# A change to a kernel

A Trainium2 kernel in Tile. Each change is traced through the code before it is run; then its result is given, and at the end why.

## The inputs

From the reference program:

~~~python
kernel_name = 'mk_hybrid_d2_jaxref_r8_9e3780'
~~~

The reference program's inputs, by name, type and shape:

~~~text
L0_attn_a_x: float32 [4, 256, 256]
L0_attn_a_Wk: float32 [256, 256]
L0_attn_a_bk: float32 [256]
L0_attn_a_Wv: float32 [256, 256]
L0_attn_a_bv: float32 [256]
L0_attn_a_Wr: float32 [256, 256]
L0_attn_a_br: float32 [256]
L0_attn_a_Wo: float32 [256, 256]
L0_attn_a_bo: float32 [256]
L0_attn_a_tmk: float32 [256]
L0_attn_a_tmv: float32 [256]
L0_attn_a_tmr: float32 [256]
L0_attn_a_u: float32 [256]
L0_attn_a_w: float32 [256]
L0_attn_b_in_proj_w: float32 [1160, 256]
L0_attn_b_conv_w: float32 [640, 4]
L0_attn_b_conv_b: float32 [640]
L0_attn_b_dt_bias: float32 [8]
L0_attn_b_A_log: float32 [8]
L0_attn_b_D: float32 [8]
L0_attn_b_norm_w: float32 [512]
L0_attn_b_out_proj_w: float32 [256, 512]
L0_ffn_wg: float32 [256, 8]
L0_ffn_W: float32 [8, 256, 256]
L0_ffn_b: float32 [8, 256]
L1_attn_a_Wq: float32 [256, 256]
L1_attn_a_Wk: float32 [256, 64]
L1_attn_a_Wv: float32 [256, 64]
L1_attn_a_Wo: float32 [256, 256]
L1_attn_a_bo: float32 [256]
L1_attn_b_Wq: float32 [256, 256]
L1_attn_b_Wkv: float32 [256, 128]
L1_attn_b_Wo: float32 [256, 256]
L1_attn_b_bo: float32 [256]
L1_ffn_router_w: float32 [32, 256]
L1_ffn_gate_w: float32 [32, 96, 256]
L1_ffn_up_w: float32 [32, 96, 256]
L1_ffn_down_w: float32 [32, 256, 96]
~~~

## The kernel

This version passes the check below. Parts that the changes do not touch are left out, as marked.

~~~python
import itertools
from contextlib import ExitStack
import concourse.bass as bass
import concourse.tile as tile
from concourse import mybir
from concourse.masks import make_identity
from concourse._compat import with_exitstack
from concourse.bass_types import dram_disjoint_views
F32 = mybir.dt.float32
I32 = mybir.dt.int32
U32 = mybir.dt.uint32
AF = mybir.ActivationFunctionType
ALU = mybir.AluOpType
AX = mybir.AxisListType
PSUM = bass.MemoryType.PSUM
P = 128
D = 256
NC = D // P
NG = 2
TG = 512
S = 256
NT = TG // P
E0 = 8
# ... lines 24 to 53 stand in the diff
e1d*3 e1b*4 e1a*4 e1b*4 e1a*4 e1b*4 e1a*4 e1b*4 e1a*4 b0n*14 b0a b0k*2 b0q*8 b0v*2 b0p*5 b0b*2
b0w*9 b0c b0f*7 b0p*10 b0b*2 b0w*5 b0c b0w*9 b0c b0f*7 b0p*10 b0b*2 b0w*5 b0c b0w*9 b0c b0f*7
b0p*5 b0b*2 b0w*9 b0c b0f*7 b1n*14 b1a b1k*2 b1q*8 b1v*2 b1p*5 b1b*2 b1w*9 b1c b1f*7 b1p*10 b1b*2
b1w*5 b1c b1w*9 b1c b1f*7 b1p*10 b1b*2 b1w*5 b1c b1w*9 b1c b1f*7 b1p*5 b1b*2 b1w*9 b1c b1f*7
# ... lines 58 to 69 stand in the diff
def follow(streams, order):
    for part in order.split():
        name, _, count = part.partition("*")
        for _ in range(int(count or 1)):
            next(streams[name])
    for name, stream in streams.items():
        assert next(stream, None) is None and stream.gi_frame is None, name
@with_exitstack
def two_blocks(ctx: ExitStack, tc: tile.TileContext, a: dict, out: bass.AP):
    nc = tc.nc
    const = ctx.enter_context(tc.tile_pool(name="const", bufs=1))
    small = ctx.enter_context(tc.tile_pool(name="small", bufs=3))
    com = ctx.enter_context(tc.tile_pool(name="com", bufs=2))
    ps = ctx.enter_context(tc.tile_pool(name="ps", bufs=1, space=PSUM))
# ... lines 84 to 86 left out
    def bank(tag, name):
        n = next(places, None) or next(turns[tag])
        return ps.tile([P, 512], F32, tag=f"bank{n}", name=name)
# ... lines 90 to 98 left out
    for g in range(NG):
        x.append(const.tile([P, NT, D], F32, tag=f"x{g}", name=f"x{g}"))
# ... lines 101 to 104 left out
    ident = const.tile([P, P], F32, tag="ident", name="ident")
    make_identity(nc, ident)
    neghalf = const.tile([P, NT], F32, tag="neghalf", name="neghalf")
    nc.gpsimd.memset(neghalf, -0.5)
    full = const.tile([P, 1], F32, tag="full", name="full")
    nc.vector.memset(full, 0.0)
    row = const.tile([P, 3 * D + 3 * NH], F32, tag="row", name="row")
    bo0, bo1a, bo1b = (row[:, i * D:(i + 1) * D] for i in range(3))
# ... lines 113 to 118 stand in the diff
        done.append(dram.tile([ROWS, D], F32, tag=f"done{g}", name=f"done{g}"))
        sent_to.append(dram_disjoint_views(sent[g], NT * TOPK))
        first_sent.append(dram.tile([E0 * CAP, D], F32, tag=f"fsent{g}", name=f"fsent{g}"))
        first_done.append(dram.tile([E0 * CAP, D], F32, tag=f"fdone{g}", name=f"fdone{g}"))
        first_to.append(dram_disjoint_views(first_sent[g], NT))
    def rsqrt(dst, src, n):
        nc.gpsimd.tensor_tensor(dst, src, neghalf[:, :n], ALU.pow)
    def project(dst, w, rhs, n=NC):
        for c in range(n):
            nc.tensor.matmul(dst, w(c), rhs(c), start=(c == 0), stop=(c == n - 1))
    def add_row(g, r):
        nc.gpsimd.tensor_tensor(
            x[g], x[g], r.unsqueeze(1).to_broadcast([P, NT, D]), ALU.add)
    streams, pools = {}, {}
    def run(generator):
        while True:
            try:
                next(generator)
            except StopIteration as e:
                return e.value
# ... lines 139 to 145 stand in the diff
        for t in range(NT):
            nc.vector.bn_stats(st[:, t, :], xg[:, t, :])
            nc.vector.bn_aggr(mv[:, t, :], st[:, t, :])
            yield
        var = small.tile([P, NT], F32, tag="var", name=f"var_{name}")
        nc.vector.tensor_scalar(var, mv[:, :, 1], 1e-5, None, ALU.add)
        rstd = small.tile([P, NT], F32, tag="rstd", name=f"rstd_{name}")
        rsqrt(rstd, var, NT)
        yield
# ... lines 155 to 161 stand in the diff
                                 bias=shift[:, t:t + 1], scale=rstd[:, t:t + 1])
            yield
        xnT = None if dst else com.tile([P, NC, TG], F32, tag="xnT", name=f"xnT_{name}")
        out.append(xnT)
        for c in range(NC):
            pt = mm_tile(f"pt_{name}_{c}")
            for t in range(NT):
                nc.tensor.transpose(
                    pt[:, t * P:(t + 1) * P], xn[:, t, c * P:(c + 1) * P], ident)
            yield
            if dst:
                nc.scalar.copy(dst(c), pt.rearrange("p (b s) -> p b s", b=2))
# ... lines 174 to 189 stand in the diff
        yield
        nc.vector.tensor_tensor(x[g][:, t, :], po[:, :D], x[g][:, t, :], ALU.add)
        yield
    def shift_mix(n, g, fix):
        wk, wv, wr, wo, tm, omt, bkuw, minus, neg2w, bv, br = fix
        kept_ = {}
        def new(n_, e):
            return pools["a0"].tile([P, 2, S], F32, tag=n_, name=f"{n_}_{g}_{e}")
        def flat(t):
            return t.rearrange("p b s -> p (b s)")
        def begin():
            pool = pools["a0"]
            xp = kept_["xp"] = pool.tile([P, NC, 2, S + 1], F32, tag="xp", name=f"xp_{g}")
            kept_["yT"] = pool.tile([P, NC, TG], F32, tag="yT", name=f"yT_{g}")
# ... lines 204 to 206 left out
        def bias():
# ... lines 208 to 222 left out
        def mixed(dst, w2, es):
            xp = kept_["xp"]
            dst = dst.rearrange("p (b s) -> p b s", b=2)
# ... lines 226 to 291 left out
    def first_ffn(n, name, g, fix, W, bias):
        wg, desc, base8, before, every, full = fix
        name = f"{name}_{g}"
        kept_, xe, xT = {}, {}, {}
        def new(n_, w=E0, k=NT):
            return small.tile([P, k, w], F32, tag=f"f0{n_}", name=f"{n_}_{name}", bufs=2)
        def route_():
# ... lines 299 to 326 left out
            pr = mm_tile(f"pr_{name}")
# ... lines 328 to 344 left out
            over = new("over", 1)
            nc.vector.tensor_scalar(over, rank, float(CAP), 1e6, ALU.is_ge, ALU.mult)
            nc.vector.tensor_tensor(over, over, slot, ALU.add)
            to = small.tile([P, NT], U32, tag="f0to", name=f"to_{name}", bufs=2)
# ... lines 349 to 355 left out
        def send():
            xn, to = kept_["xn"], kept_["to"]
            for t in range(NT):
                nc.gpsimd.indirect_dma_start(
                    out=first_to[g][t],
                    out_offset=bass.IndirectOffsetOnAxis(ap=to[:, t:t + 1], axis=0),
                    in_=xn[:, t, :], in_offset=None, bounds_check=E0 * CAP - 1,
                    oob_is_err=False)
                yield
        def weigh():
            back_ = small.tile([P, NT], U32, tag="f0bk", name=f"bk_{name}", bufs=2)
            nc.vector.tensor_scalar(
                back_, kept_["over"].rearrange("p t o -> p (t o)"), float(E0 * CAP - 1), None,
                ALU.min)
            ex = kept_["ex"]
            gate, pm = new("gate", 1), new("pm", 1)
            nc.vector.tensor_reduce(pm, ex, AX.X, ALU.max)
            nc.vector.tensor_reduce(gate, ex, AX.X, ALU.add)
            nc.vector.reciprocal(gate, gate)
# ... lines 375 to 388 stand in the diff
                        px[:, j * P:(j + 1) * P],
                        xe[q][:, j // NC, (j % NC) * P:(j % NC + 1) * P], ident)
                yield
                xT[q] = pools["f0"].tile([P, 2, NC, P], F32, tag="xT", name=f"xT_{name}_{q}")
# ... lines 393 to 411 stand in the diff
            for t in range(NT):
                yb = pools["f0"].tile([P, D], F32, tag="yb", name=f"yb_{name}_{t}", bufs=4)
                nc.gpsimd.indirect_dma_start(
                    out=yb, out_offset=None, in_=first_done[g],
                    in_offset=bass.IndirectOffsetOnAxis(ap=kept_["back"][:, t:t + 1], axis=0),
                    bounds_check=E0 * CAP - 1, oob_is_err=False)
                due.append(yb)
                yield
        def add():
            for t in range(NT):
                nc.vector.scalar_tensor_tensor(
                    x[g][:, t, :], due[t], kept_["gate"][:, t, :], x[g][:, t, :],
# ... lines 424 to 428 left out
    def state_space(n, g, fix):
        win, wout, cw, nw, m384, strict, negA = fix
        name = f"b0_{g}"
        held = []
        tiles = [(DI + j * P, P) for j in range(4)] + [(2 * DI, NS), (2 * DI + NS, NS)]
        hT, sg, kept_ = [None] * 6, [None] * NT, {}
        def norm():
            yield from norm_steps(g, name, held)
        def times():
            xnT = held[1]
# ... lines 439 to 649 left out
        held, kept_ = [], {}
# ... lines 651 to 794 left out
    def top_four(g, name, pool, xnT, rw):
# ... lines 796 to 801 left out
        nc.vector.tensor_reduce(mx, pl, AX.X, ALU.max)
        ex = pool.tile([P, NT, E1], F32, tag="f1ex", name=f"ex_{name}", bufs=1)
        nc.vector.tensor_tensor(ex, pl, mx.to_broadcast([P, NT, E1]), ALU.subtract)
# ... lines 805 to 807 left out
        m8 = pool.tile([P, NT, 8], F32, tag="f1m8", name=f"m8_{name}")
        i8 = pool.tile([P, NT, 8], U32, tag="f1i8", name=f"i8_{name}")
        for t in range(NT):
            nc.vector.max(m8[:, t, :], ex[:, t, :])
            nc.vector.max_index(i8[:, t, :], m8[:, t, :], ex[:, t, :])
        f8 = pool.tile([P, NT, 8], F32, tag="f1f8", name=f"f8_{name}")
# ... lines 814 to 829 stand in the diff
                f8[:, :, :TOPK].unsqueeze(3).to_broadcast([P, NT, TOPK, E1]), ALU.is_equal)
            yield
            chosen = pool.tile([P, NT, E1], F32, tag="f1ch", name=f"ch_{name}", bufs=1)
            nc.vector.tensor_reduce(
                chosen, sel.rearrange("p t j e -> p t e j"), AX.X, ALU.add)
            upto = pool.tile([P, NT, E1], F32, tag="f1up", name=f"up_{name}", bufs=1)
# ... lines 836 to 840 left out
            pr = mm_tile(f"pr_{name}")
            nc.tensor.matmul(pr[:, E1:(NT + 1) * E1], ones, upto.rearrange("p t e -> p (t e)"),
# ... lines 843 to 855 left out
            nc.vector.scalar_tensor_tensor(
                slot, f8[:, :, :TOPK], float(CAP), rank, ALU.mult, ALU.add)
            over = pool.tile([P, NT, TOPK], F32, tag="f1ov", name=f"ov_{name}")
            nc.vector.tensor_scalar(over, rank, float(CAP), 1e6, ALU.is_ge, ALU.mult)
            nc.vector.tensor_tensor(over, over, slot, ALU.add)
            to = pool.tile([P, NT, TOPK], U32, tag="f1to", name=f"to_{name}")
            nc.vector.tensor_copy(to, over)
            kept_.update(xn=xn, m8=m8, over=over, to=to)
            yield
            most = pool.tile([P, 1], F32, tag="f1most", name=f"most_{name}")
            nc.vector.tensor_reduce(most, pr[:, NT * E1:(NT + 1) * E1], AX.X, ALU.max)
            nc.vector.tensor_tensor(full, full, most, ALU.max)
            yield
        def send():
            xn, to = kept_["xn"], kept_["to"]
# ... lines 871 to 877 stand in the diff
                    yield
# ... lines 879 to 898 stand in the diff
                for k in range(2):
                    for c in range(NC):
                        j = k * NC + c
                        nc.tensor.transpose(
                            px[:, j * P:(j + 1) * P], xe[q][:, k, c * P:(c + 1) * P], ident)
                yield
                xT[q] = pools["act"].tile([P, 2, NC, P], F32, tag="xT", name=f"xT_{name}_{q}")
                nc.scalar.copy(xT[q].rearrange("p k c t -> p (k c t)"), px)
                yield
        def gate():
            gu = made["gu"]
# ... lines 910 to 918 stand in the diff
                yield
                nc.vector.tensor_tensor(h[q], h[q], pgu[:, :, I1:], ALU.mult)
                yield
        def turn_back():
            for q in range(pairs):
# ... lines 924 to 927 left out
                hT[q] = pools["act"].tile([I1, 2, P], F32, tag="hT", name=f"hT_{name}_{q}")
                nc.vector.tensor_copy(hT[q].rearrange("p k t -> p (k t)"), ph[:, :2 * P])
                yield
        def down():
            dw = made["dw"]
# ... lines 933 to 958 stand in the diff
                for j in range(TOPK):
                    nc.vector.scalar_tensor_tensor(
                        x[g][:, t, :], due[t, j], kept_["wt"][:, t, j:j + 1], x[g][:, t, :],
                        ALU.mult, ALU.add)
                    yield
# ... lines 964 to 969 stand in the diff
        held = []
        run(norm_steps(g, name, held))
        xnT = held[1]
        def new(n, w=E0):
            return small.tile([P, NT, w], F32, tag=f"f0{n}", name=f"{n}_{name}", bufs=2)
        pl = mm_tile(f"pl_{name}")[:, :NT * E0].rearrange("p (t e) -> p t e", e=E0)
        for t in range(NT):
            project(pl[:, t, :], lambda c: xnT[:, c, t * P:(t + 1) * P], lambda c: wg[:, c, :])
        mx, ls, ex, sm, pm, key, km, comb = (
            new("mx", 1), new("ls"), new("ex"), new("gate", 1), new("pm", 1), new("key"),
            new("km", 1), new("oh"))
        nc.vector.tensor_reduce(mx, pl, AX.X, ALU.max)
        nc.vector.tensor_tensor(ls, pl, mx.to_broadcast([P, NT, E0]), ALU.subtract)
        nc.scalar.activation(ex, ls, AF.Exp)
        nc.vector.tensor_reduce(sm, ex, AX.X, ALU.add)
        nc.vector.tensor_reduce(pm, ex, AX.X, ALU.max)
        nc.vector.reciprocal(sm, sm)
        nc.vector.tensor_tensor(pm, pm, sm, ALU.mult)
        nc.vector.scalar_tensor_tensor(
            key, ls, 0.0, desc.unsqueeze(1).to_broadcast([P, NT, E0]), ALU.is_ge, ALU.mult)
# ... lines 990 to 1007 stand in the diff
                        x[g][:, t, :], ye[:, h, :], comb[:, t, e:e + 1], x[g][:, t, :],
                        ALU.mult, ALU.add)
    def all_second(name, g, rw, iota, gu, dw):
        pool, name = pools["act"], f"{name}_{g}"
        held = []
        run(norm_steps(g, name, held))
        xnT = held[1]
        ex, _, f8 = run(top_four(g, name, pool, xnT, rw))
        wt = pool.tile([P, NT, E1], F32, tag="f1wa", name=f"wa_{name}", bufs=1)
        for t in range(NT):
            nc.vector.tensor_scalar(wt[:, t, :], iota, f8[:, t, 0:1], None, ALU.is_equal)
            for j in range(1, TOPK):
# ... lines 1020 to 1022 left out
        sm = pool.tile([P, NT, 1], F32, tag="f1sm", name=f"sm_{name}")
# ... lines 1024 to 1031 left out
            h = pool.tile([P, TG], F32, tag="xe", name=f"h_{name}_{e}", bufs=3)[:I1]
# ... lines 1033 to 1042 left out
    def open_pool(name, bufs, side="left"):
        n = times_open[name] = times_open.get(name, 0) + 1
        stages[name] = ExitStack()
        pools[name] = stages[name].enter_context(
            tc.tile_pool(name=f"{name}_{n}", bufs=bufs, side=side))
# ... lines 1048 to 1051 left out
    made = {}
    def first_block():
        w0 = open_pool("w0", 1, "right")
        open_pool("f0", 2, "right")
        wa0 = open_pool("wa0", 1)
        open_pool("a0", 2)
        def of(pool, name, *shape):
            return pool.tile(list(shape), F32, tag=name, name=f"{name}_{times_open['w0']}")
        vec = of(wa0, "vec", P, NC, 8)
        wk, wv, wr, wo = (of(wa0, n, P, NC, D) for n in ("wk", "wv", "wr", "wo"))
        omt = of(wa0, "omt", P, NC, 3)
        wk1, wv1 = (of(wa0, n, P, NC, D) for n in ("wk1", "wv1"))
        bkuw, minus, neg2w = (of(wa0, n, P, NC) for n in ("bkuw", "minus", "neg2w"))
# ... lines 1065 to 1071 stand in the diff
        m384, strict = of(w0, "m384", P, S + P), of(w0, "strict", P, P)
        negA = of(w0, "negA", P, NH)
        def load_a():
            nc.scalar.dma_start(vec, a["vec"])
            yield
# ... lines 1077 to 1086 left out
        def share(i, whole, part):
            for t, by in ((part, tm), (whole, omt)):
                for c in range(NC):
                    nc.scalar.activation(t[:, c, :], whole[:, c, :], AF.Copy, scale=by[:, c, i:i + 1])
                    yield
        def load_f():
            nc.sync.dma_start(wg, a["L0f_wg"])
            yield
            nc.gpsimd.memset(nil, 0.0)
# ... lines 1096 to 1114 stand in the diff
                nc.gpsimd.iota(i, pattern=[[step, E0]], base=base, channel_multiplier=0)
                yield
                nc.vector.tensor_copy(t, i)
                yield
            nc.gpsimd.memset(every, 1.0)
            yield
            nc.gpsimd.memset(before, 1.0)
            nc.gpsimd.affine_select(
                before, before, pattern=[[1, P]], compare_op=ALU.is_gt, fill=0.0,
                base=0, channel_multiplier=-1)
            yield
        def load_s():
            nc.sync.dma_start(row, a["row"].partition_broadcast(P))
# ... lines 1128 to 1131 left out
        def fix_s():
# ... lines 1133 to 1140 left out
            nc.gpsimd.affine_select(
                strict, strict, pattern=[[-1, P]], compare_op=ALU.is_gt, fill=0.0,
                base=0, channel_multiplier=1)
# ... lines 1144 to 1148 left out
        streams.update(la=load_a(), ka=fix_a(), kk=share(0, wk, wk1), kv=share(1, wv, wv1), ls=load_s(), lf=load_f(), kf=fix_f(), ks=fix_s())
        made.update(
            W=W, bias=bias, nil=nil,
            shift=((wk1, wk), (wv1, wv), wr, wo, tm, omt, bkuw, minus, neg2w, bv, br),
            first=(wg, desc, base8, before, every, full),
            space=(win, wout, cw, nw, m384, strict, negA))
    def to_space():
        close_pools("a0", "wa0")
        open_pool("b0", 2)
        yield
# ... lines 1159 to 1162 left out
    def second_weights():
# ... lines 1164 to 1166 left out
        gu = made["gu"] = w1.tile([P, NC, 2, E1, I1], F32, tag="gu", name=f"gu_{n}")
        dw = made["dw"] = w1.tile([I1, E1, D], F32, tag="dw", name=f"dw_{n}")
# ... lines 1169 to 1181 left out
    wa, wb = (
        [const.tile([P, NC, AG, P], F32, tag=f"wq{l}", name=f"wq{l}"),
         const.tile([P, NC, P], F32, tag=f"wk{l}", name=f"wk{l}"),
         const.tile([P, NC, AG * AD], F32, tag=f"wv{l}", name=f"wv{l}"),
         const.tile([P, NC, D], F32, tag=f"wo{l}", name=f"wo{l}")] for l in "ab")
    rw = const.tile([P, NC, E1], F32, tag="rw", name="rw")
    every, before = (const.tile([P, P], F32, tag=n, name=n) for n in ("every", "before"))
    unit = const.tile([P, 32], F32, tag="unit", name="unit")
    iota = const.tile([P, E1], F32, tag="iota", name="iota")
# ... lines 1191 to 1193 left out
    nmx = [const.tile([P, AG, P], F32, tag=f"nmx{i}", name=f"nmx{i}") for i in range(2)]
    zero = nc.gpsimd.to_reg(0.0)
    def load_1():
        for ws, l in ((wa, "a"), (wb, "b")):
            for t, n in zip(ws, ("Wq", "Wk", "Wv", "Wo")):
                nc.sync.dma_start(t, a[f"L1{l}_{n}"])
                yield
        nc.sync.dma_start(rw, a["L1f_router"])
        yield
    def clear():
        for g in range(NG):
            for i in range(ROWS // (4 * P)):
                nc.sync.dma_start(
# ... lines 1207 to 1217 stand in the diff
            tri, tri, pattern=[[-1, S]], compare_op=ALU.is_ge, fill=NEG, base=P,
            channel_multiplier=1)
        yield
        nc.vector.tensor_reduce(unit, ident.rearrange("p (s r) -> p r s", s=AG), AX.X, ALU.add)
        yield
        nc.gpsimd.iota(ii, pattern=[[1, S]], base=0, channel_multiplier=0)
        yield
        nc.vector.tensor_copy(kaug, ii)
        nc.vector.tensor_scalar(
            kaug, kaug, unit[:, AD + 1:AD + 2], unit[:, AD:AD + 1], ALU.mult, ALU.subtract)
        kblk = kaug.rearrange("p (j r) -> p j r", r=32)[:, 1:, :]
        nc.vector.tensor_tensor(
            kblk, kblk, unit[:, AD + 2:AD + 9].unsqueeze(2).to_broadcast([P, 7, 32]), ALU.add)
        yield
        nc.gpsimd.memset(slope, 0.0)
        for c in range(4):
            for s in range(AG):
                nc.gpsimd.affine_select(
                    slope[:, c:c + 1], slope[:, c:c + 1], pattern=[[0, 1]],
                    compare_op=ALU.not_equal, fill=float((2.0 ** -0.5) ** (c * AG + s + 1)),
                    base=-(32 * s + AD + 1), channel_multiplier=1)
            yield
        for t in vaug:
            nc.gpsimd.memset(t, 0.0)
            nc.gpsimd.memset(t[:, :, :, AD:AD + 1], 1.0)
            yield
        for i, t in enumerate(nmx):
            nc.gpsimd.memset(t, 0.0)
            far = t.rearrange("p c (s r) -> p (c s) r", s=AG)[:, :, AD + 2:AD + 9]
            nc.gpsimd.memset(far, -1e4)
            nc.gpsimd.affine_select(
                far, far, pattern=[[0, 16], [32, 7]], compare_op=ALU.is_ge, fill=0.0,
                base=31 - i * P, channel_multiplier=-1)
# ... lines 1251 to 1257 stand in the diff
            streams[f"x{g}"] = enter(g)
        for g in range(NG):
# ... lines 1260 to 1266 stand in the diff
            first_ffn(f"G{g}", "f01", g, made["first"], made["W"], made["bias"])
        streams.update(P2=to_second(), lw=second_weights())
        for g in range(NG):
            attention(f"a{g}", "a1", g, *attn_a)
        for g in range(NG):
            second_ffn(f"e{g}", "f10", g, paths)
# ... lines 1273 to 1279 stand in the diff
    streams.clear()
    count = small.tile([P, 1], I32, tag="count", name="count")
    nc.vector.tensor_copy(count, full)
    held = nc.values_load(count[0:1, 0:1], min_val=0, max_val=TG)
    def take(stream, count):
        for _ in range(count):
            next(stream)
    def run_all():
        for s in streams.values():
            run(s)
        streams.clear()
    close_pools("act", "w1")
    with tc.If(held > CAP):
        first_block()
        for g in range(NG):
            streams[f"x{g}"] = enter(g)
        run_all()
        for g in range(NG):
# ... lines 1298 to 1304 stand in the diff
            v, u, l, y, o, z = (streams.pop(f"S{k}") for k in "vulyoz")
            run_all()
            for _ in range(2):
# ... lines 1308 to 1314 stand in the diff
            for name, at, fix in (("a", "g10", attn_a), ("b", "g11", attn_b)):
                attention("c", f"{name}2", g, *fix)
                p, b, w, c, f = (streams.pop(f"c{k}") for k in "pbwcf")
                run_all()
# ... lines 1319 to 1325 left out
                all_second(at, g, rw, iota, made["gu"], made["dw"])
# ... lines 1327 to 1331 left out
def _layout(i):
# ... lines 1333 to 1364 left out
    kv = i["L1_attn_b_Wkv"]
# ... lines 1366 to 1389 left out
~~~

## The check

Each version is built for the chip and then run in the instruction-level simulator with its race detector on. The run must end, and the outputs must be finite and agree with the reference within bounds. A version can fail by a data race, a semaphore race, a deadlock, NaN or inf, wrong values, a read of memory that it has not written, or a refusal by the build. The simulator fills memory that was never written with NaN and refuses most reads of bytes that still belong to an earlier tile. Tile gives a tile its slot at its first write; tiles of one tag take their slots in the order in which the code first writes them, while other ready work may be reordered; a deadlock over slots is found when the kernel is built. The race detector takes semaphore waits and drains, with what follows from them, as order. Queue order serves between TensorE's matmuls and transposes, except in the row-tile case below; on another engine it does not order a compute instruction's write after an earlier compute instruction's read, whatever the distance. It also counts as data races, when nothing orders them, two engines on one PSUM bank and 32-partition quadrant, reads included; two matmuls from different row tiles of one tiling mode into one bank and quadrant; and two Pool instructions in which different Q7 cores both read or both write the same 16 partitions, the cores being counted from each operand's start partition. A wait on an engine's compute instruction covers its earlier compute instructions. Most reads of SBUF or PSUM bytes last written under another tensor's name are refused, padding included.

## Change 1, to the kernel above

~~~diff
--- before.py
+++ after.py
@@ -24,30 +24,35 @@
 E1 = 32
 I1 = 96
 TOPK = 4
-CAP = 96
+CAP = 128
 ROWS = E1 * CAP
+END = 8
+INFO = D + 1 + 2 * TOPK
 NH, HP, NS = 8, 64, 64
 DI = NH * HP
 AH, AG, AD = 16, 4, 16
 NEG = -1e30
 UNITS = ((0, 0), (0, 1), (1, 1), (1, 0))
 ORDER = """
-x0*4 x1*4 la*5 ka ls*5 lf*14 kf*6 ks*6 A0n*15 A0b A0m*5 kk*4 A0k0*8 kv*4 A0v0*5 A0k1*8 A0v1*5
+x0*4 x1*4 la*5 ka ls*5 lf*9 kf*6 ks*6 A0n*15 A0b A0m*5 kk*4 A0k0*8 kv*4 A0v0*5 A0k1*8 A0v1*5
 A0r0*2 A0r1*2 A0o*8 A1n*15 A1b A1m*5 A1k0*8 A1v0*5 A1k1*8 A1v1*5 A1r0*2 A1r1*2 A1o*8 F0r*22 F0s*4
-F0w F0f F0t*2 F0e*3 F0f F0t*2 F0e*3 F0f F0t*2 F0e*3 F0b*4 F0a*4 F1r*22 F1s*4 F1w F1f F1t*2 F1e*3
-F1f F1t*2 F1e*3 F1f F1t*2 F1e*3 F1b*4 F1a*4 PS l1*9 cl*12 k1*14 S0n*14 S0d*9 S0c*12 S0h*24 S0g*8
-S0m*4 S0v*6 S0u*4 S0l*12 S0y*4 S0o*4 S0z*19 S0v*6 S0u*4 S0l*12 S0y*4 S0o*4 S0z*19 S1n*14 S1d*9
-S1c*12 S1h*24 S1g*8 S1m*4 S1v*6 S1u*4 S1l*12 S1y*4 S1o*4 S1z*19 S1v*6 S1u*4 S1l*12 S1y*4 S1o*4
-S1z*19 G0r*22 G0s*4 G0w G0f G0t*2 G0e*3 G0f G0t*2 G0e*3 G0f G0t*2 G0e*3 G0b*4 G0a*4 G1r*22 G1s*4
-G1w G1f G1t*2 G1e*3 G1f G1t*2 G1e*3 G1f G1t*2 G1e*3 G1b*4 G1a*4 P2 lw*13 a0n*14 a0a a0k*2 a0q*8
-a0v*2 a0p*5 a0b*2 a0w*9 a0c a0f*7 a0p*10 a0b*2 a0w*5 a0c a0w*9 a0c a0f*7 a0p*10 a0b*2 a0w*5 a0c
-a0w*9 a0c a0f*7 a0p*5 a0b*2 a0w*9 a0c a0f*7 a1n*14 a1a a1k*2 a1q*8 a1v*2 a1p*5 a1b*2 a1w*9 a1c
-a1f*7 a1p*10 a1b*2 a1w*5 a1c a1w*9 a1c a1f*7 a1p*10 a1b*2 a1w*5 a1c a1w*9 a1c a1f*7 a1p*5 a1b*2
-a1w*9 a1c a1f*7 e0r*23 e0s*16 e0w e0f e0t*2 e0g*3 e0h*2 e0d*3 e0f e0t*2 e0g*3 e0h*2 e0d*3 e0f
+F0w F0f F0t*2 F0e*3 F0f F0t*2 F0e*3 F0f F0t*2 F0e*3 F0f F0t*2 F0e*3 F0b*4 F0a*4 F1r*22 F1s*4 F1w
+F1f F1t*2 F1e*3 F1f F1t*2 F1e*3 F1f F1t*2 F1e*3 F1f F1t*2 F1e*3 F1b*4 F1a*4 PS l1*9 ce*9 cl*16
+k1*18 S0n*14 S0d*9 S0c*12 S0h*24 S0g*8 S0m*4 S0v*6 S0u*4 S0l*12 S0y*4 S0o*4 S0z*19 S0v*6 S0u*4
+S0l*12 S0y*4 S0o*4 S0z*19 S1n*14 S1d*9 S1c*12 S1h*24 S1g*8 S1m*4 S1v*6 S1u*4 S1l*12 S1y*4 S1o*4
+S1z*19 S1v*6 S1u*4 S1l*12 S1y*4 S1o*4 S1z*19 G0r*22 G0s*4 G0w G0f G0t*2 G0e*3 G0f G0t*2 G0e*3 G0f
+G0t*2 G0e*3 G0f G0t*2 G0e*3 G0b*4 G0a*4 G1r*22 G1s*4 G1w G1f G1t*2 G1e*3 G1f G1t*2 G1e*3 G1f G1t*2
+G1e*3 G1f G1t*2 G1e*3 G1b*4 G1a*4 P2 lw*13 a0n*14 a0a a0k*2 a0q*8 a0v*2 a0p*5 a0b*2 a0w*9 a0c
+a0f*7 a0p*10 a0b*2 a0w*5 a0c a0w*9 a0c a0f*7 a0p*10 a0b*2 a0w*5 a0c a0w*9 a0c a0f*7 a0p*5 a0b*2
+a0w*9 a0c a0f*7 a1n*14 a1a a1k*2 a1q*8 a1v*2 a1p*5 a1b*2 a1w*9 a1c a1f*7 a1p*10 a1b*2 a1w*5 a1c
+a1w*9 a1c a1f*7 a1p*10 a1b*2 a1w*5 a1c a1w*9 a1c a1f*7 a1p*5 a1b*2 a1w*9 a1c a1f*7 e0r*23 e0s*16
+e0w e0f e0t*2 e0g*3 e0h*2 e0d*3 e0f e0t*2 e0g*3 e0h*2 e0d*3 e0f e0t*2 e0g*3 e0h*2 e0d*3 e0f e0t*2
+e0g*3 e0h*2 e0d*3 e0f e0t*2 e0g*3 e0h*2 e0d*3 e0f e0t*2 e0g*3 e0h*2 e0d*3 e0f e0t*2 e0g*3 e0h*2
+e0d*3 e0f e0t*2 e0g*3 e0h*2 e0d*3 e0f e0t*2 e0g*3 e0h*2 e0d*3 e0f e0t*2 e0g*3 e0h*2 e0d*3 e0f
 e0t*2 e0g*3 e0h*2 e0d*3 e0f e0t*2 e0g*3 e0h*2 e0d*3 e0f e0t*2 e0g*3 e0h*2 e0d*3 e0f e0t*2 e0g*3
-e0h*2 e0d*3 e0f e0t*2 e0g*3 e0h*2 e0d*3 e0f e0t*2 e0g*3 e0h*2 e0d*3 e0f e0t*2 e0g*3 e0h*2 e0d*3
-e0f e0t*2 e0g*3 e0h*2 e0d*3 e0f e0t*2 e0g*3 e0h*2 e0d*3 e0f e0t*2 e0g*3 e0h*2 e0d*3 e0b*4 e0a*4
-e0b*4 e0a*4 e0b*4 e0a*4 e0b*4 e0a*4 e1r*23 e1s*16 e1w e1f e1t*2 e1g*3 e1h*2 e1d*3 e1f e1t*2 e1g*3
+e0h*2 e0d*3 e0f e0t*2 e0g*3 e0h*2 e0d*3 e0f e0t*2 e0g*3 e0h*2 e0d*3 e0b*4 e0a*4 e0b*4 e0a*4 e0b*4
+e0a*4 e0b*4 e0a*4 e1r*23 e1s*16 e1w e1f e1t*2 e1g*3 e1h*2 e1d*3 e1f e1t*2 e1g*3 e1h*2 e1d*3 e1f
+e1t*2 e1g*3 e1h*2 e1d*3 e1f e1t*2 e1g*3 e1h*2 e1d*3 e1f e1t*2 e1g*3 e1h*2 e1d*3 e1f e1t*2 e1g*3
 e1h*2 e1d*3 e1f e1t*2 e1g*3 e1h*2 e1d*3 e1f e1t*2 e1g*3 e1h*2 e1d*3 e1f e1t*2 e1g*3 e1h*2 e1d*3
 e1f e1t*2 e1g*3 e1h*2 e1d*3 e1f e1t*2 e1g*3 e1h*2 e1d*3 e1f e1t*2 e1g*3 e1h*2 e1d*3 e1f e1t*2
 e1g*3 e1h*2 e1d*3 e1f e1t*2 e1g*3 e1h*2 e1d*3 e1f e1t*2 e1g*3 e1h*2 e1d*3 e1f e1t*2 e1g*3 e1h*2
@@ -58,12 +63,15 @@
 f0r*23 f0s*16 f0w f0f f0t*2 f0g*3 f0h*2 f0d*3 f0f f0t*2 f0g*3 f0h*2 f0d*3 f0f f0t*2 f0g*3 f0h*2
 f0d*3 f0f f0t*2 f0g*3 f0h*2 f0d*3 f0f f0t*2 f0g*3 f0h*2 f0d*3 f0f f0t*2 f0g*3 f0h*2 f0d*3 f0f
 f0t*2 f0g*3 f0h*2 f0d*3 f0f f0t*2 f0g*3 f0h*2 f0d*3 f0f f0t*2 f0g*3 f0h*2 f0d*3 f0f f0t*2 f0g*3
-f0h*2 f0d*3 f0f f0t*2 f0g*3 f0h*2 f0d*3 f0f f0t*2 f0g*3 f0h*2 f0d*3 f0b*4 f0a*4 f0b*4 f0a*4 f0b*4
-f0a*4 f0b*4 f0a*4 f1r*23 f1s*16 f1w f1f f1t*2 f1g*3 f1h*2 f1d*3 f1f f1t*2 f1g*3 f1h*2 f1d*3 f1f
+f0h*2 f0d*3 f0f f0t*2 f0g*3 f0h*2 f0d*3 f0f f0t*2 f0g*3 f0h*2 f0d*3 f0f f0t*2 f0g*3 f0h*2 f0d*3
+f0f f0t*2 f0g*3 f0h*2 f0d*3 f0f f0t*2 f0g*3 f0h*2 f0d*3 f0f f0t*2 f0g*3 f0h*2 f0d*3 f0b*4 f0a*4
+f0b*4 f0a*4 f0b*4 f0a*4 f0b*4 f0a*4 f1r*24 f1s*16 f1w f1f f1t*2 f1g*3 f1h*2 f1d*3 f1f f1t*2 f1g*3
+f1h*2 f1d*3 f1f*2 f1c f1t*2 f1g*3 f1h*2 f1d*3 f1f f1t*2 f1g*3 f1h*2 f1d*3 f1f f1t*2 f1g*3 f1h*2
+f1d*3 f1f f1t*2 f1g*3 f1h*2 f1d*3 f1f f1t*2 f1g*3 f1h*2 f1d*3 f1f f1t*2 f1g*3 f1h*2 f1d*3 f1f
 f1t*2 f1g*3 f1h*2 f1d*3 f1f f1t*2 f1g*3 f1h*2 f1d*3 f1f f1t*2 f1g*3 f1h*2 f1d*3 f1f f1t*2 f1g*3
-f1h*2 f1d*3 f1f f1t*2 f1g*3 f1h*2 f1d*3 f1f f1t*2 f1g*3 f1h*2 f1d*3 f1f f1t*2 f1g*3 f1h*2 f1d*3
-f1f f1t*2 f1g*3 f1h*2 f1d*3 f1f f1t*2 f1g*3 f1h*2 f1d*3 f1f f1t*2 f1g*3 f1h*2 f1d*3 f1b*4 f1a*4
-f1b*4 f1a*4 f1b*4 f1a*4 f1b*4 f1a*4 z0*4 z1*4
+f1h*2 f1d*3 f1f f1t*2 f1g*3 f1h*2 f1d*2 f1c*2 f1m*2 f1f f1t*2 f1g*3 f1h*2 f1d*2 f1c*2 f1m*2 f1f
+f1t*2 f1g*3 f1h*2 f1d*2 f1c*2 f1m*2 f1f f1t*2 f1g*3 f1h*2 f1d*2 f1c*2 f1m*4 f1b*4 f1a*4 f1b*4
+f1a*4 f1b*4 f1a*4 f1b*4 f1a*4 z0*4 z1*4
 """
 BANKS = """
 """
@@ -113,6 +121,9 @@
     dtb, alog, dres = (row[:, 3 * D + i * NH:3 * D + (i + 1) * NH] for i in range(3))
     dram = ctx.enter_context(tc.tile_pool(name="dram", bufs=1, space=bass.MemoryType.DRAM))
     sent, sent_to, done = [], [], []
+    end_sent = dram.tile([ROWS, INFO], F32, tag="end_sent", name="end_sent")
+    end_done = dram.tile([(E1 - END) * CAP + 1, D], F32, tag="end_done", name="end_done")
+    end_to = dram_disjoint_views(end_sent, NT * TOPK)
     first_sent, first_to, first_done = [], [], []
     for g in range(NG):
         sent.append(dram.tile([ROWS, D], F32, tag=f"sent{g}", name=f"sent{g}"))
@@ -139,7 +150,7 @@
     def chain(functions):
         for f in functions:
             yield from f()
-    def norm_steps(g, name, out, dst=None):
+    def norm_steps(g, name, out, dst=None, xn=None):
         xg = x[g]
         st = small.tile([P, NT, 6], F32, tag="bnst", name=f"st_{name}")
         mv = small.tile([P, NT, 2], F32, tag="bnmv", name=f"mv_{name}")
@@ -155,7 +166,8 @@
         shift = small.tile([P, NT], F32, tag="shift", name=f"shift_{name}")
         nc.vector.scalar_tensor_tensor(shift, mv[:, :, 0], -1.0, rstd, ALU.mult, ALU.mult)
         yield
-        xn = com.tile([P, NT, D], F32, tag="xn", name=f"xn_{name}")
+        if xn is None:
+            xn = com.tile([P, NT, D], F32, tag="xn", name=f"xn_{name}")
         out.append(xn)
         for t in range(NT):
             nc.scalar.activation(xn[:, t, :], xg[:, t, :], AF.Identity,
@@ -174,16 +186,6 @@
             else:
                 nc.scalar.copy(xnT[:, c, :], pt)
             yield
-    def pieces(i):
-        at = 0
-        while at < P:
-            e, used = divmod(i * P + at, CAP)
-            n = next(n for n in (P, P // 2, P // 4)
-                     if n <= min(CAP - used, P - at) and at % n == 0)
-            yield e, slice(at, at + n)
-            at += n
-    def tiles_of(t, q):
-        return t[q * 2 * P:(q + 1) * 2 * P, :].rearrange("(k p) d -> p k d", k=2)
     def project_steps(g, t, name, lhs, w, n):
         po = mm_tile(f"po_{name}_{t}")
         project(po[:, :D], lhs, w, n)
@@ -375,14 +377,15 @@
             nc.vector.tensor_tensor(gate, gate, pm, ALU.mult)
             kept_.update(gate=gate, back=back_)
             yield
-        pairs = E0 * CAP // (2 * P)
+        def at(t, q):
+            return t[q * 2 * CAP:(q + 1) * 2 * CAP, :].rearrange("(k p) d -> p k d", k=2)
         def fetch():
-            for q in range(pairs):
+            for q in range(E0 // 2):
                 xe[q] = pools["f0"].tile([P, 2, D], F32, tag="xe", name=f"xe_{name}_{q}", bufs=3)
-                nc.sync.dma_start(xe[q], tiles_of(first_sent[g], q))
+                nc.sync.dma_start(xe[q], at(first_sent[g], q))
                 yield
         def turn():
-            for q in range(pairs):
+            for q in range(E0 // 2):
                 px = mm_tile(f"px_{name}_{q}")
                 for j in range(2 * NC):
                     nc.tensor.transpose(
@@ -393,19 +396,19 @@
                 nc.scalar.copy(xT[q].rearrange("p k c t -> p (k c t)"), px)
                 yield
         def work():
-            for q in range(pairs):
+            for q in range(E0 // 2):
                 py = mm_tile(f"py_{name}_{q}")
                 for j in range(2):
-                    for e, at in pieces(2 * q + j):
-                        project(py[at, j * D:(j + 1) * D], lambda c: xT[q][:, j, c, at],
-                                lambda c: W[:, c, e * D:(e + 1) * D])
+                    e = 2 * q + j
+                    project(py[:, j * D:(j + 1) * D], lambda c: xT[q][:, j, c, :],
+                            lambda c: W[:, c, e * D:(e + 1) * D])
                 yield
                 ye = pools["f0"].tile([P, 2, D], F32, tag="ye", name=f"ye_{name}_{q}")
                 nc.vector.tensor_tensor(
-                    ye, py.rearrange("p (k d) -> p k d", k=2), bias[:, 2 * q:2 * q + 2, :],
+                    ye.rearrange("p k d -> p (k d)"), py, bias[:, 2 * q * D:2 * (q + 1) * D],
                     ALU.add)
                 yield
-                nc.sync.dma_start(tiles_of(first_done[g], q), ye)
+                nc.sync.dma_start(at(first_done[g], q), ye)
                 yield
         due = []
         def back():
@@ -814,16 +817,33 @@
         nc.vector.tensor_copy(f8, i8)
         yield
         return ex, m8, f8
-    def second_ffn(n, name, g, fix):
-        rw, iota, before, ones, full = fix
+    def second_ffn(n, name, g, fix, end=0):
+        rw, iota, before, ones, full, tokens, numbers = fix
         name = f"{name}_{g}"
-        pairs = E1 * CAP // (2 * P)
-        kept_, xe, xT, h, hT = {}, {}, {}, {}, {}
+        pairs = E1 // 2
+        through = pairs - end // 2
+        sent_, sent_to_, done_ = (
+            (end_sent, end_to, end_done) if end else (sent[g], sent_to[g], done[g]))
+        kept_, xe, xT, h, hT, due = {}, {}, {}, {}, {}, {}
+        def share(m8, wt):
+            sm = pools["act"].tile([P, NT, 1], F32, tag="f1sm", name=f"sm_{name}")
+            nc.vector.tensor_reduce(sm, m8[:, :, :TOPK], AX.X, ALU.add)
+            nc.vector.reciprocal(sm, sm)
+            nc.vector.tensor_tensor(
+                wt, m8[:, :, :TOPK], sm.to_broadcast([P, NT, TOPK]), ALU.mult)
         def route():
-            held = []
-            yield from norm_steps(g, name, held)
-            pool, (xn, xnT) = pools["act"], held
+            held, pool, wide = [], pools["act"], None
+            if end:
+                wide = pool.tile([P, NT, INFO], F32, tag="wide", name=f"wide_{name}", bufs=1)
+            yield from norm_steps(g, name, held, xn=wide[:, :, :D] if end else None)
+            xn, xnT = held
             _, m8, f8 = yield from top_four(g, name, pool, xnT, rw)
+            if end:
+                xn = wide
+                nc.vector.tensor_copy(wide[:, :, D], tokens)
+                nc.vector.tensor_copy(wide[:, :, D + 1:D + 1 + TOPK], f8[:, :, :TOPK])
+                share(m8, wide[:, :, D + 1 + TOPK:])
+                yield
             sel = pool.tile([P, NT, TOPK, E1], F32, tag="sel", name=f"sel_{name}", bufs=1)
             nc.vector.tensor_tensor(
                 sel, iota.unsqueeze(1).unsqueeze(1).to_broadcast([P, NT, TOPK, E1]),
@@ -871,7 +891,7 @@
             for t in range(NT):
                 for j in range(TOPK):
                     nc.gpsimd.indirect_dma_start(
-                        out=sent_to[g][t * TOPK + j],
+                        out=sent_to_[t * TOPK + j],
                         out_offset=bass.IndirectOffsetOnAxis(ap=to[:, t, j:j + 1], axis=0),
                         in_=xn[:, t, :], in_offset=None, bounds_check=ROWS - 1,
                         oob_is_err=False)
@@ -879,20 +899,25 @@
         def weigh():
             pool, m8 = pools["act"], kept_["m8"]
             back_ = pool.tile([P, NT, TOPK], U32, tag="f1bk", name=f"bk_{name}")
-            nc.vector.tensor_scalar(back_, kept_["over"], float(ROWS - 1), None, ALU.min)
+            last = through * 2 * CAP if end else ROWS - 1
+            nc.vector.tensor_scalar(back_, kept_["over"], float(last), None, ALU.min)
             wt = pool.tile([P, NT, TOPK], F32, tag="f1wt", name=f"wt_{name}")
-            sm = pool.tile([P, NT, 1], F32, tag="f1sm", name=f"sm_{name}")
-            nc.vector.tensor_reduce(sm, m8[:, :, :TOPK], AX.X, ALU.add)
-            nc.vector.reciprocal(sm, sm)
-            nc.vector.tensor_tensor(
-                wt, m8[:, :, :TOPK], sm.to_broadcast([P, NT, TOPK]), ALU.mult)
+            share(m8, wt)
             kept_.update(wt=wt, back=back_)
             yield
+        def rows(t, q):
+            return t[q * 2 * CAP:(q + 1) * 2 * CAP, :].rearrange("(k p) d -> p k d", k=2)
         def fetch():
             for q in range(pairs):
                 xe[q] = pools["act"].tile([P, 2, D], F32, tag="xe", name=f"xe_{name}_{q}", bufs=3)
-                nc.sync.dma_start(xe[q], tiles_of(sent[g], q))
-                yield
+                nc.sync.dma_start(xe[q], rows(sent_, q)[:, :, :D])
+                yield
+                if end and q == 2:
+                    info = kept_["info"] = pools["act"].tile(
+                        [P, end, INFO - D], F32, tag="info", name=f"info_{name}", bufs=1)
+                    nc.sync.dma_start(
+                        info, sent_[through * 2 * CAP:, D:].rearrange("(k p) d -> p k d", k=end))
+                    yield
         def turn():
             for q in range(pairs):
                 px = mm_tile(f"px_{name}_{q}")
@@ -910,9 +935,8 @@
             for q in range(pairs):
                 pgu = mm_tile(f"pgu_{name}_{q}")[:, :4 * I1].rearrange("p (k i) -> p k i", k=2)
                 for k in range(2):
-                    for e, at in pieces(2 * q + k):
-                        project(pgu[at, k, :], lambda c: xT[q][:, k, c, at],
-                                lambda c: gu[:, c, :, e, :])
+                    project(pgu[:, k, :], lambda c: xT[q][:, k, c, :],
+                            lambda c: gu[:, c, :, 2 * q + k, :])
                 yield
                 h[q] = pools["act"].tile([P, 2, I1], F32, tag="he", name=f"he_{name}_{q}")
                 nc.scalar.activation(h[q], pgu[:, :, :I1], AF.Silu)
@@ -933,26 +957,59 @@
             for q in range(pairs):
                 py = mm_tile(f"py_{name}_{q}")
                 for k in range(2):
-                    for e, at in pieces(2 * q + k):
-                        nc.tensor.matmul(py[at, k * D:(k + 1) * D], hT[q][:, k, at],
-                                         dw[:, e, :], start=True, stop=True)
+                    nc.tensor.matmul(py[:, k * D:(k + 1) * D], hT[q][:, k, :],
+                                     dw[:, 2 * q + k, :], start=True, stop=True)
                 yield
                 ye = pools["act"].tile([P, 2, D], F32, tag="ye", name=f"ye_{name}_{q}")
                 nc.vector.tensor_copy(ye.rearrange("p k d -> p (k d)"), py)
-                yield
-                nc.sync.dma_start(tiles_of(done[g], q), ye)
-                yield
-        due = {}
+                due["ye", q] = ye
+                yield
+                if q < through:
+                    nc.sync.dma_start(rows(done_, q), ye)
+                    yield
+        def claim():
+            pool, info = pools["act"], kept_["info"]
+            mine = pool.tile([P, end, TOPK], F32, tag="mine", name=f"mine_{name}", bufs=1)
+            nc.vector.tensor_tensor(
+                mine, info[:, :, 1:1 + TOPK],
+                iota[:, E1 - end:].unsqueeze(2).to_broadcast([P, end, TOPK]), ALU.is_equal)
+            nc.vector.tensor_tensor(mine, mine, info[:, :, 1 + TOPK:], ALU.mult)
+            sw = pool.tile([P, end, 1], F32, tag="sw", name=f"sw_{name}", bufs=1)
+            nc.vector.tensor_reduce(sw, mine, AX.X, ALU.add)
+            yield
+            for i in range(end):
+                to = pool.tile([P, AG, P], F32, tag="pT", name=f"cw_{name}_{i}", bufs=6)
+                to = to.rearrange("p c q -> p (c q)")
+                nc.vector.tensor_scalar(
+                    to, numbers, info[:, i, 0:1], sw[:, i, :], ALU.is_equal, ALU.mult)
+                due["to", i] = to
+                yield
+        def collect():
+            two = [bank(k, f"pend_{name}_{k}") for k in ("acc", "st")]
+            for i in range(end):
+                q, k = through + i // 2, i % 2
+                for t in range(NT):
+                    nc.tensor.matmul(
+                        two[t // 2][:, t % 2 * D:(t % 2 + 1) * D],
+                        due["to", i][:, t * P:(t + 1) * P], due["ye", q][:, k, :],
+                        start=(i == 0 and t % 2 == 0), stop=(i == end - 1 and t % 2 == 1))
+                yield
+            for t in range(0, NT, 2):
+                xt = x[g][:, t:t + 2, :]
+                nc.vector.tensor_tensor(
+                    xt, two[t // 2].rearrange("p (k d) -> p k d", k=2), xt, ALU.add)
+                yield
         def back():
+            last = through * 2 * CAP if end else ROWS - 1
             for t in range(NT):
                 for j in range(TOPK):
                     yb = due[t, j] = pools["act"].tile(
                         [P, D], F32, tag="yb", name=f"yb_{name}_{t}_{j}", bufs=6)
                     nc.gpsimd.indirect_dma_start(
-                        out=yb, out_offset=None, in_=done[g],
+                        out=yb, out_offset=None, in_=done_,
                         in_offset=bass.IndirectOffsetOnAxis(
                             ap=kept_["back"][:, t, j:j + 1], axis=0),
-                        bounds_check=ROWS - 1, oob_is_err=False)
+                        bounds_check=last, oob_is_err=False)
                     yield
         def add():
             for t in range(NT):
@@ -964,6 +1021,9 @@
         for k, f in (("r", route), ("s", send), ("w", weigh), ("f", fetch), ("t", turn),
                      ("g", gate), ("h", turn_back), ("d", down), ("b", back), ("a", add)):
             streams[n + k] = f()
+        if end:
+            streams[n + "c"] = claim()
+            streams[n + "m"] = collect()
     def all_first(name, g, fix, W, bias):
         wg, desc = fix[:2]
         name = f"{name}_{g}"
@@ -990,18 +1050,15 @@
         nc.vector.tensor_reduce(km, key, AX.X, ALU.max)
         nc.vector.tensor_tensor(comb, key, km.to_broadcast([P, NT, E0]), ALU.is_equal)
         nc.vector.tensor_tensor(comb, comb, pm.to_broadcast([P, NT, E0]), ALU.mult)
-        for pr in range(E0 // 2):
-            both = pools["f0"].tile([P, 2, D], F32, tag="xe", name=f"ba_{name}_{pr}", bufs=3)
-            nc.sync.dma_start(
-                both.rearrange("p k d -> p (k d)"),
-                bias[2 * pr:2 * pr + 2, :].rearrange("e d -> (e d)").partition_broadcast(P))
-            for t in range(NT):
+        for t in range(NT):
+            for pr in range(E0 // 2):
                 pe = mm_tile(f"pe_{name}_{t}_{pr}")
                 project(pe, lambda c: xnT[:, c, t * P:(t + 1) * P],
                         lambda c: W[:, c, pr * 512:(pr + 1) * 512])
                 ye = pools["f0"].tile([P, 2, D], F32, tag="ye", name=f"ya_{name}_{t}_{pr}")
                 nc.vector.tensor_tensor(
-                    ye, pe.rearrange("p (k d) -> p k d", k=2), both, ALU.add)
+                    ye.rearrange("p k d -> p (k d)"), pe, bias[:, pr * 512:(pr + 1) * 512],
+                    ALU.add)
                 for h in range(2):
                     e = 2 * pr + h
                     nc.vector.scalar_tensor_tensor(
@@ -1065,7 +1122,7 @@
         tm = vec[:, :, 0:3]
         bk, bv, br, u, w = (vec[:, :, i] for i in range(3, 8))
         W, wg = of(w0, "W", P, NC, E0 * D), of(w0, "wg", P, NC, E0)
-        bias, nil = of(w0, "bias", P, E0 * CAP // P, D), of(w0, "nil", P, D)
+        bias, nil = of(w0, "bias", P, E0 * D), of(w0, "nil", P, D)
         desc, base8 = of(w0, "desc", P, E0), of(w0, "base8", P, E0)
         win, wout = of(w0, "win", P, NC, 2 * DI + 2 * NS + NH), of(w0, "wout", P, 4, D)
         cw, nw = of(w0, "cw", P, 6, 5), of(w0, "nw", P, 4)
@@ -1096,19 +1153,16 @@
             yield
             for g in range(NG):
                 nc.sync.dma_start(
-                    first_sent[g].rearrange("(p k) d -> p k d", p=P),
-                    nil.unsqueeze(1).to_broadcast([P, E0 * CAP // P, D]))
+                    first_sent[g].rearrange("(p k) d -> p k d", k=E0),
+                    nil.unsqueeze(1).to_broadcast([P, E0, D]))
                 yield
             for i in range(4):
                 at = slice(i * 512, (i + 1) * 512)
                 nc.sync.dma_start(W[:, :, at], a["L0f_W"][:, :, at])
                 yield
-            for i in range(E0 * CAP // P):
-                for e in range(i * P // CAP, ((i + 1) * P - 1) // CAP + 1):
-                    lo, hi = max(e * CAP - i * P, 0), min((e + 1) * CAP - i * P, P)
-                    nc.sync.dma_start(
-                        bias[lo:hi, i, :], a["L0f_b"][e, :].partition_broadcast(hi - lo))
-                yield
+            nc.sync.dma_start(
+                bias, a["L0f_b"].rearrange("e d -> (e d)").partition_broadcast(P))
+            yield
         def fix_f():
             for t, step, base in ((desc, -1, E0), (base8, CAP, 0)):
                 i = w0.tile([P, E0], I32, tag="whole", name="whole", bufs=2)
@@ -1207,11 +1261,32 @@
                     sent[g][i * 4 * P:(i + 1) * 4 * P, :].rearrange("(p k) d -> p k d", k=4),
                     made["nil"].unsqueeze(1).to_broadcast([P, 4, D]))
                 yield
+    def clear_end():
+        n = E1 * CAP // (4 * P)
+        for i in range(4):
+            to = end_sent[i * n * P:(i + 1) * n * P, :].rearrange("(p k) d -> p (k d)", k=n)
+            nc.sync.dma_start(to[:, :n * D].rearrange("p (k d) -> p k d", k=n),
+                              made["nil"].unsqueeze(1).to_broadcast([P, n, D]))
+            yield
+            nc.sync.dma_start(to[:, n * D:], made["nil"][:, :n * (INFO - D)])
+            yield
+        nc.sync.dma_start(end_done[(E1 - END) * CAP:, :], made["nil"][0:1, :])
+        yield
     def fix_1():
         ii = pools["w0"].tile([P, S], I32, tag="ii", name="ii")
         nc.gpsimd.iota(ii[:, :E1], pattern=[[1, E1]], base=0, channel_multiplier=0)
         yield
         nc.vector.tensor_copy(iota, ii[:, :E1])
+        yield
+        ij = pools["w0"].tile([P, TG], I32, tag="ij", name="ij")
+        nc.gpsimd.iota(ij, pattern=[[1, TG]], base=0, channel_multiplier=0)
+        yield
+        nc.vector.tensor_copy(numbers, ij)
+        yield
+        ik = pools["w0"].tile([P, NT], I32, tag="ik", name="ik")
+        nc.gpsimd.iota(ik, pattern=[[P, NT]], base=0, channel_multiplier=1)
+        yield
+        nc.vector.tensor_copy(tokens, ik)
         yield
         nc.gpsimd.memset(tri, 0.0)
         nc.gpsimd.affine_select(
@@ -1251,7 +1326,9 @@
             yield
     attn_a = (*wa, bo1a, lambda c, s: s * 4 + c, None)
     attn_b = (*wb, bo1b, lambda c, s: c * AG + s, slope)
-    paths = (rw, iota, before, every, full)
+    tokens = const.tile([P, NT], F32, tag="tokens", name="tokens")
+    numbers = const.tile([P, TG], F32, tag="numbers", name="numbers")
+    paths = (rw, iota, before, every, full, tokens, numbers)
     with tc.manual_schedule():
         first_block()
         for g in range(NG):
@@ -1260,7 +1337,7 @@
             shift_mix(f"A{g}", g, made["shift"])
         for g in range(NG):
             first_ffn(f"F{g}", "f00", g, made["first"], made["W"], made["bias"])
-        streams.update(PS=to_space(), l1=load_1(), cl=clear(), k1=fix_1())
+        streams.update(PS=to_space(), l1=load_1(), cl=clear(), ce=clear_end(), k1=fix_1())
         for g in range(NG):
             state_space(f"S{g}", g, made["space"])
         for g in range(NG):
@@ -1273,7 +1350,7 @@
         for g in range(NG):
             attention(f"b{g}", "b1", g, *attn_b)
         for g in range(NG):
-            second_ffn(f"f{g}", "f11", g, paths)
+            second_ffn(f"f{g}", "f11", g, paths, end=END if g == NG - 1 else 0)
         for g in range(NG):
             streams[f"z{g}"] = leave(g)
         follow(streams, ORDER)
@@ -1298,7 +1375,7 @@
             shift_mix("A", g, made["shift"])
             run_all()
         for g in range(NG):
-            all_first("g00", g, made["first"], made["W"], a["L0f_b"])
+            all_first("g00", g, made["first"], made["W"], made["bias"])
         run(to_space())
         for g in range(NG):
             state_space("S", g, made["space"])
@@ -1308,7 +1385,7 @@
                 for s, count in ((v, 6), (u, 4), (l, 12), (y, 4), (o, 4), (z, 19)):
                     take(s, count)
         for g in range(NG):
-            all_first("g01", g, made["first"], made["W"], a["L0f_b"])
+            all_first("g01", g, made["first"], made["W"], made["bias"])
         run(to_second())
         run(second_weights())
         for g in range(NG):
~~~

### Trace

1. The diff in order.
   - Constants: `CAP` 96→128, new `END = 8`, `INFO = 265`. `ORDER` gets new counts and streams `ce`, `f1c`, `f1m`.
   - DRAM tiles `end_sent` [4096, 265] and `end_done` [3073, 256], with views `end_to`.
   - `norm_steps` accepts an `xn`. `pieces` and `tiles_of` go.
   - `first_ffn`: 4 pairs, whole experts, bias as [P, 2048].
   - `second_ffn`: `wide`, `share`, `info`, `claim`, `collect`, and a shortened store for `end`.
   - `all_first` takes the bias tile and swaps its loops.
   - `first_block`: `bias` resized, one broadcast load, 8-row clears.
   - `clear_end`; `fix_1` fills `numbers` and `tokens`; `paths` has 7 entries.

2. Do the stream counts match `follow`, which asserts that each stream is exhausted?
   - `load_f`: 1 (wg) + 1 (nil) + 2 + 4 + 1 (bias) = 9, `lf*9`.
   - `clear`: 2 × 4096/512 = 16, `cl*16`. `clear_end`: 4×2+1 = 9, `ce*9`. `fix_1` gains four yields, 14→18, `k1*18`.
   - `F0`, `F1`, `G0`, `G1` each show four `f t*2 e*3` groups, for E0//2 = 4.
   - `e0`, by line: 4+3+4+3+2 = 16 fetches. `f0`: 3+4+3+3+3 = 16.
   - `f1` route has one extra yield, 24. Fetch yields twice at q=2, matching `f1f*2` in the third group. `f1d*3` stands 12 times and `f1d*2` four times, matching `q < through` with through = 16−4 = 12.
   - `claim`: 1+8 = 9, against one plus four times two. `collect`: 8+2 = 10, against 2+2+2+4.
   - Both `S` streams keep two rounds. All printed counts agree.

3. Are the first block's rows placed correctly? `at(t,q)` covers 256q to 256q+255. With k the expert inside the pair, row p of half j belongs to expert 2q+j. For q=0 the rows are 0–255, for q=3 they are 768–1023, the last of 1024. `py[:, j*D:(j+1)*D]` starts with its own `start`. The second group's start clears bits of the finished first group but not its data, so nothing is lost. Bias columns 2qD to 2(q+1)D hold exactly those experts, as does `pr * 512` in `all_first`. `first_sent` is cleared as 128×8 rows, all 1024. This holds.

4. Is anything in `end_sent` unwritten when fetched? n = 8. Each i takes 1024 rows as [128, 2120]. The first DMA covers columns 0–2047 and the second columns 2048–2119, i.e. 72 = 8×9, read from `nil`, which is 256 wide and fully memset. Four trips cover 4096 rows. `ce` precedes `P2`, and `made["nil"]` comes from the block still in use by `clear`. `end_done` row 3072 is the one-row slice written from `nil[0:1, :]`. It closes.

5. Does `wide` hold 265 written columns before the scatter? ScalarE writes 0–255 through `xn[:, t, :]`. Column 256 is `tokens`, 257–260 are `f8`, and `wide[:, :, D + 1 + TOPK:]` is 261–264, four weights from `share`. The transposes read only the first 256. `xn = wide` then goes to `kept_`, and `send` reads [P, 265] against 265-wide views with `bounds_check=4095`. The index writers `numbers` and `tokens` are filled in `k1`. Their names are bound before `follow` runs, so the closures resolve.

6. Do `info` rows match their experts? `sent_[3072:, 256:]` with k=8 gives [128, 8, 9], the tile's shape. Plane i is expert 24+i. `mine` compares four expert numbers with `iota[:, 24:]` broadcast to [P, 8, 4], then multiplies by the weights; `sw` is the matching weight. An empty row has token 0, experts 0 and weights 0. Nothing equals 24..31, so `sw` = 0. Its `ye` is Silu(0)·0 = 0, finite. No NaN enters the products.

7. Is the collection matrix oriented correctly? `to[p, n]` is (n == token)·sw. Both pointer scalars are fp32, so the Trainium skill's rule on DVE scalar operands, that two share one dtype, is kept. The matmul contracts over rows p: stationary `to[:, tP:(t+1)P]`, moving `ye[:, k, :]`, output token × D. i=0 uses q=12, k=0; i=5 uses q=14, k=1; i=7 uses q=15, k=1. Expert 2q+k = 24+i each time. Tokens are t·128+p from `pattern=[[P, NT]]` with `channel_multiplier=1`, the layout of `x[g][:, t, :]`.

8. Can one half of a bank destroy the other? At i=0, t=0 has `start` and t=1 does not. By the Trainium skill's "PSUM — Partial Sum Buffer", a first_mm clears the bits of the whole bank in the written quadrants, and a matmul without it overwrites where they are clear. So t=0 clears and writes 0–255, t=1 overwrites 256–511, and i=1..7 only add. t=2 and t=3 repeat this in the other bank. A start on t=1 would have wiped t=0's bits, but none is there. TensorE writes run in issue order and all use full row tiles. The Vector reads come after i=7 in code, with Tile's dependencies on the tiles.

9. Could an `mm_tile` allocation between `f1m` steps want the banks held by `collect`? It asks for `acc` and `st`; the turn table is in omitted lines 84–86. Attention and state space, finished by then, would be the users of separate roles. The printed lines show no clash, and this part stays unproved.

10. Can slots block? `ye` of q=12 is last read by `f1m*2` before `f1d` of q=13. `pT` tiles have 6 slots; two are made and consumed per pair, after attention is done. `yb` keeps 4 live of 6. `info`, `mine`, `sw` and `wide` are made once each. `f1sm` is made twice, each consumed inside `share`. No cycle appears.

11. Does the gather count the last experts twice? `last` = 3072. Slots of experts 0..23 are 0–3071, all written by q=0..11. Larger slots clamp to row 3072, which is zero, so their term in `add` vanishes while `collect` supplies it. Overflow beyond 128 raises `full` above `CAP` and the conditional branch recomputes.

12. Operand legality: `collect` adds one PSUM input and one SBUF input; iota, memsets and gathers stay off PSUM. Space grows by about 4 KiB in `w0` (bias +2048, `ij` 2048, `ik`), 2 KiB in const and about 4.7 KiB in `act` (`wide` 4240 plus `info`, `mine`, `sw`). The total cannot be formed from the printed lines.

13. No fault follows from the printed lines. The riskiest new access is the half-bank accumulation in `collect`, closed by `start=(i == 0 and t % 2 == 0)`. What remains open is the hidden bank table and the space total. The forecast is a pass.

Verdict before the run: it passes the check (chance of passing: 80 in 100).

### Result

The version passed the check.

## Why change 1 passed

A near version deadlocked:

~~~text
DeadlockException: Deadlock detected!
Tile yb_f11_1_1_2_6901 (needed by I-6904, InstDMACopy from kernel.py::1008) is waiting for a slot of tag 'yb' of pool 'act_1' (bufs=6); all of that tag's slots are held by yb_f11_1_0_0_6873, yb_f11_1_0_1_6877, yb_f11_1_0_2_6881, yb_f11_1_0_3_6885, yb_f11_1_1_0_6893, yb_f11_1_1_1_6897.
Tile pend_f11_1_1_6745 (needed by I-6748, InstMatmult from kernel.py::992) is waiting for a slot of tag 'bank7' of pool 'ps' (bufs=1); all of that tag's slots are held by pend_f11_1_0_6744.
If the tiles on a line above must be live at the same time, raise bufs= for their tag or give some of them another tag.
  line 1463, in kernel: with tile.TileContext(nc) as tc:
~~~

From that version to this one:

~~~diff
--- before.py
+++ after.py
@@ -986,5 +986,5 @@
                 yield
         def collect():
-            two = [bank("acc", f"pend_{name}_{k}") for k in range(2)]
+            two = [bank(k, f"pend_{name}_{k}") for k in ("acc", "st")]
             for i in range(end):
                 q, k = through + i // 2, i % 2
@@ -993,5 +993,5 @@
                         two[t // 2][:, t % 2 * D:(t % 2 + 1) * D],
                         due["to", i][:, t * P:(t + 1) * P], due["ye", q][:, k, :],
-                        start=(i == 0), stop=(i == end - 1))
+                        start=(i == 0 and t % 2 == 0), stop=(i == end - 1 and t % 2 == 1))
                 yield
             for t in range(0, NT, 2):
~~~

The easiest place to break is `collect`, which keeps four running sums, two per PSUM bank, open across four expert pairs. Two choices help to hold it.

First, `for k in ("acc", "st")` asks for two roles. The near version asked for `"acc"` twice, and its message puts both tiles on tag `bank7` with `bufs=1`. `pend_f11_1_1` is first written at i=0, t=2. `pend_f11_1_0` stays live until the additions after i=7, and its later matmuls stand behind that write in code order. Neither can go first. The `yb` line, with all six slots held, is likely a follow-on: the additions that free `yb` come later in code than the `collect` additions. The slot rule comes from the message.

Second, `start=(i == 0 and t % 2 == 0)`. By the Trainium skill's "PSUM — Partial Sum Buffer", a start clears the written bits of the whole bank in the written quadrants. Only the even half starts; the odd half finds its bits clear and overwrites, and later matmuls add. With the near version's `start=(i == 0)`, the odd half's start would clear the even half's bits, and i=1 would overwrite expert 24's share there. That effect is not run, since the build stopped first.

On a chip. No chip run of this version is shown, and a pass in the simulator leaves that open.

The trace in hindsight. The forecast was right. Step 8 decided the sums: one start per bank, then additions through i=7. The recounts agree: 9 yields in `claim`, 10 in `collect`, 16 fetches for `e0` and `f0`, 2120 columns per cleared block, 4688 bytes added in `act`.

Step 9 rested on the left-out bank table and noted the two roles without finding that two `"acc"` requests would share a bank. The pass settles that doubt for `("acc", "st")`, and also the space total left open in step 12. Step 10 looked at `ye`, `pT` and `yb` slots but not at the two `pend` tiles, the place where the near version deadlocked.

To carry over. When a change keeps several PSUM accumulations open together, check that tiles live at once draw different bank tags where a tag has one slot, and that halves sharing a bank and quadrant have one start at most, on the first matmul issued there.
